# Spline stage rescheduled: the chain that builds the weights, the final sum and the store moved to other buffers and other places in the loop

A Trainium2 kernel in raw Bass, reviewed for correctness before it was run.

## The reference

~~~python
import numpy as np
import jax
import jax.numpy as jnp
def _softmax(x, axis=-1):
    return jax.nn.softmax(x, axis=axis)
def _gelu(x):
    return jax.nn.gelu(x, approximate=True)
def _silu(x):
    return jax.nn.silu(x)
def _sigmoid(x):
    return jax.nn.sigmoid(x)
def _layernorm(x, axis=-1, eps=1e-05):
    m = jnp.mean(x, axis=axis, keepdims=True)
    v = jnp.var(x, axis=axis, keepdims=True)
    return (x - m) / jnp.sqrt(v + eps)
def _scatter_add(tgt, idx, src, axis=0):
    return tgt.at[idx].add(src)
def _segment_sum(src, seg, n):
    return jax.ops.segment_sum(src, seg, n)
kernel_name = 'mk_conv_seq_d2_conv_nchw128_r2_e094ff'
def setup_inputs(seed: int=0):
    np.random.seed(seed)
    _w = jnp.asarray
    def _rec_inputs():
        import jax
        import jax.numpy as jnp
        _gk = jax.random.key(seed)
        x = -0.0003957 + 1 * jax.random.normal(jax.random.fold_in(_gk, 1), (32, 64, 56, 56), jnp.float32)
        return x
    x = _rec_inputs()
    def _L0_conv_setup():
        import jax, jax.numpy as jnp
        import numpy as np
        from jax import lax
        EPS = 1e-05
        def _conv3x3(x, w):
            return lax.conv_general_dilated(x, w, window_strides=(1, 1), padding=((1, 1), (1, 1)), dimension_numbers=('NCHW', 'OIHW', 'NCHW'))
        def _batchnorm(y, gamma, beta):
            mean = jnp.mean(y, axis=(0, 2, 3), keepdims=True)
            var = jnp.var(y, axis=(0, 2, 3), keepdims=True)
            inv = lax.rsqrt(var + EPS)
            return (y - mean) * inv * gamma[None, :, None, None] + beta[None, :, None, None]
        key = jax.random.key(seed)
        k1, k2, k3 = jax.random.split(key, 3)
        N, C, H, W = (32, 64, 56, 56)
        x = jax.random.normal(k1, (N, C, H, W), dtype=jnp.float32)
        w1 = jax.random.normal(k2, (C, C, 3, 3), dtype=jnp.float32) * 0.05
        w2 = jax.random.normal(k3, (C, C, 3, 3), dtype=jnp.float32) * 0.05
        gamma1 = jnp.ones((C,), jnp.float32)
        beta1 = jnp.zeros((C,), jnp.float32)
        gamma2 = jnp.ones((C,), jnp.float32)
        beta2 = jnp.zeros((C,), jnp.float32)
        return {'x': x, 'w1': w1, 'gamma1': gamma1, 'beta1': beta1, 'w2': w2, 'gamma2': gamma2, 'beta2': beta2}
    _L0_conv_all = _L0_conv_setup()
    _L0_conv_in = {k: v for k, v in _L0_conv_all.items() if k in ('w1', 'gamma1', 'beta1', 'w2', 'gamma2', 'beta2')}
    del _L0_conv_all
    def _L1_conv_setup():
        import jax, jax.numpy as jnp
        import numpy as np
        B, C, H, W = (16, 64, 32, 32)
        K, R = (32, 8)
        CLAMP = 1.5
        def _cubic_basis(t):
            t2 = t * t
            t3 = t2 * t
            b0 = (1.0 - 3.0 * t + 3.0 * t2 - t3) / 6.0
            b1 = (4.0 - 6.0 * t2 + 3.0 * t3) / 6.0
            b2 = (1.0 + 3.0 * t + 3.0 * t2 - 3.0 * t3) / 6.0
            b3 = t3 / 6.0
            return (b0, b1, b2, b3)
        key = jax.random.key(seed)
        ks = jax.random.split(key, 7)
        x = jax.random.normal(ks[0], (B, C, H, W), dtype=jnp.float32)
        a = jnp.ones((C,), jnp.float32) + 0.1 * jax.random.normal(ks[1], (C,), jnp.float32)
        b = 0.1 * jax.random.normal(ks[2], (C,), jnp.float32)
        alpha_table = 0.1 * jax.random.normal(ks[3], (K, R), jnp.float32)
        mix = 0.1 * jax.random.normal(ks[4], (C, R), jnp.float32)
        id_gain = jnp.ones((C,), jnp.float32) + 0.1 * jax.random.normal(ks[5], (C,), jnp.float32)
        bias = 0.1 * jax.random.normal(ks[6], (C,), jnp.float32)
        return {'x': x, 'a': a, 'b': b, 'alpha_table': alpha_table, 'mix': mix, 'id_gain': id_gain, 'bias': bias}
    _L1_conv_all = _L1_conv_setup()
    _L1_conv_in = {k: v for k, v in _L1_conv_all.items() if k in ('a', 'b', 'alpha_table', 'mix', 'id_gain', 'bias')}
    del _L1_conv_all
    return {'x': x, 'L0_conv_w1': _L0_conv_in['w1'], 'L0_conv_gamma1': _L0_conv_in['gamma1'], 'L0_conv_beta1': _L0_conv_in['beta1'], 'L0_conv_w2': _L0_conv_in['w2'], 'L0_conv_gamma2': _L0_conv_in['gamma2'], 'L0_conv_beta2': _L0_conv_in['beta2'], 'L1_conv_a': _L1_conv_in['a'], 'L1_conv_b': _L1_conv_in['b'], 'L1_conv_alpha_table': _L1_conv_in['alpha_table'], 'L1_conv_mix': _L1_conv_in['mix'], 'L1_conv_id_gain': _L1_conv_in['id_gain'], 'L1_conv_bias': _L1_conv_in['bias']}
def reference(x, L0_conv_w1, L0_conv_gamma1, L0_conv_beta1, L0_conv_w2, L0_conv_gamma2, L0_conv_beta2, L1_conv_a, L1_conv_b, L1_conv_alpha_table, L1_conv_mix, L1_conv_id_gain, L1_conv_bias):
    import jax
    import jax.numpy as jnp
    def _L0_conv_ref(x, w1, gamma1, beta1, w2, gamma2, beta2):
        import jax, jax.numpy as jnp
        import numpy as np
        from jax import lax
        EPS = 1e-05
        def _conv3x3(x, w):
            return lax.conv_general_dilated(x, w, window_strides=(1, 1), padding=((1, 1), (1, 1)), dimension_numbers=('NCHW', 'OIHW', 'NCHW'))
        def _batchnorm(y, gamma, beta):
            mean = jnp.mean(y, axis=(0, 2, 3), keepdims=True)
            var = jnp.var(y, axis=(0, 2, 3), keepdims=True)
            inv = lax.rsqrt(var + EPS)
            return (y - mean) * inv * gamma[None, :, None, None] + beta[None, :, None, None]
        w1b = w1 + lax.stop_gradient(jnp.sign(w1) - w1)
        w2b = w2 + lax.stop_gradient(jnp.sign(w2) - w2)
        out = jax.nn.relu(_batchnorm(_conv3x3(x, w1b), gamma1, beta1))
        out = _batchnorm(_conv3x3(out, w2b), gamma2, beta2)
        out = out + x
        return jax.nn.relu(out)
    def _L1_conv_ref(x, a, b, alpha_table, mix, id_gain, bias):
        import jax, jax.numpy as jnp
        import numpy as np
        B, C, H, W = (16, 64, 32, 32)
        K, R = (32, 8)
        CLAMP = 1.5
        def _cubic_basis(t):
            t2 = t * t
            t3 = t2 * t
            b0 = (1.0 - 3.0 * t + 3.0 * t2 - t3) / 6.0
            b1 = (4.0 - 6.0 * t2 + 3.0 * t3) / 6.0
            b2 = (1.0 + 3.0 * t + 3.0 * t2 - 3.0 * t3) / 6.0
            b3 = t3 / 6.0
            return (b0, b1, b2, b3)
        x_aff = x * a[None, :, None, None] + b[None, :, None, None]
        x_aff = jnp.clip(x_aff, -CLAMP, CLAMP)
        u = (x_aff + 1.0) * 0.5 * (K - 1)
        i = jnp.floor(u).astype(jnp.int32)
        t = jnp.clip(u - i.astype(u.dtype), 0.0, 1.0)
        i0 = jnp.clip(i - 1, 0, K - 1)
        i1 = jnp.clip(i, 0, K - 1)
        i2 = jnp.clip(i + 1, 0, K - 1)
        i3 = jnp.clip(i + 2, 0, K - 1)
        b0, b1, b2, b3 = _cubic_basis(t)
        spline = alpha_table[i0] * b0[..., None] + alpha_table[i1] * b1[..., None] + alpha_table[i2] * b2[..., None] + alpha_table[i3] * b3[..., None]
        y_nl = jnp.einsum('bchwr,cr->bchw', spline, mix)
        return id_gain[None, :, None, None] * x + y_nl + bias[None, :, None, None]
    def _gn(v, G=32, eps=1e-05):
        B_, C_, H_, W_ = v.shape
        g = v.reshape(B_, G, C_ // G, H_, W_)
        m = jnp.mean(g, axis=(2, 3, 4), keepdims=True)
        s = jnp.var(g, axis=(2, 3, 4), keepdims=True)
        return ((g - m) / jnp.sqrt(s + eps)).reshape(v.shape)
    def _ln_c(v, eps=1e-06):
        m = jnp.mean(v, axis=1, keepdims=True)
        s = jnp.var(v, axis=1, keepdims=True)
        return (v - m) / jnp.sqrt(s + eps)
    def _ln_t(v, eps=1e-05):
        m = jnp.mean(v, axis=-1, keepdims=True)
        s = jnp.var(v, axis=-1, keepdims=True)
        return (v - m) / jnp.sqrt(s + eps)
    def _to_tokens(v):
        B_, C_, H_, W_ = v.shape
        return v.reshape(B_, C_, H_ * W_).transpose(0, 2, 1)
    def _from_tokens(t, like):
        B_, C_, H_, W_ = like.shape
        return t.transpose(0, 2, 1).reshape(B_, C_, H_, W_)
    x = _L0_conv_ref(x, L0_conv_w1, L0_conv_gamma1, L0_conv_beta1, L0_conv_w2, L0_conv_gamma2, L0_conv_beta2)
    x = _L1_conv_ref(x, L1_conv_a, L1_conv_b, L1_conv_alpha_table, L1_conv_mix, L1_conv_id_gain, L1_conv_bias)
    return x
_drawn_inputs = setup_inputs
def setup_inputs(seed=0):
    import zlib
    import numpy as np
    out = dict(_drawn_inputs(seed))
    spreads = {'L0_conv_gamma1': (1.0, 0.2),
     'L0_conv_beta1': (0.0, 0.1),
     'L0_conv_gamma2': (1.0, 0.2),
     'L0_conv_beta2': (0.0, 0.1)}
    factors = {'L1_conv_a': 8.0, 'L1_conv_b': 5.079, 'L1_conv_alpha_table': 3.38, 'L1_conv_mix': 4.061}
    for name, (base, spread) in spreads.items():
        noise = np.random.default_rng([zlib.crc32(name.encode()), seed]).standard_normal(out[name].shape)
        drawn = base * np.exp(spread * noise) if base else spread * noise
        out[name] = jnp.asarray(drawn.astype(out[name].dtype))
    for name, factor in factors.items():
        out[name] = (out[name] * factor).astype(out[name].dtype)
    return out
~~~

## The kernel before

This version passed the check below.

~~~python
from contextlib import ExitStack
import concourse.bass as bass
from concourse import mybir
F32 = mybir.dt.float32
F16 = mybir.dt.float16
BF16 = mybir.dt.bfloat16
ALU = mybir.AluOpType
ACT = mybir.ActivationFunctionType
AX = mybir.AxisListType
N, C, H, W = 32, 64, 56, 56
P = 2 * C
PAIRS = N // 2
PX = H * W
HP, WP = H + 2, W + 2
TAPS = 9
ROWS = 8
TILE = ROWS * W
TILES = H // ROWS
BANK = 512
EPS = 1e-5
SPLIT = 64.0
K = 32
R = 8
CHUNK = PX // 2
CHUNKS = 2 * PAIRS
SUB = CHUNK // 4
MASKS = K // 2
PER_TABLE = MASKS // 4
SHIFT = 192.0
ROUND4 = 1.5 * 2.0 ** 25
GAMMA1, BETA1, GAMMA2, BETA2, SP_A, SP_B, ID_GAIN, BIAS, N_PAR = range(9)
(BN1_S, BN1_B, BN2_S, BN2_B, U_S, U_B, I_B, KAP, NKAP, KAP3, KAP2, NKAP2, C_R4, C_M1, C_1,
 N_CST) = range(16)
def wait_past(eng, sem, count):
    if not isinstance(count, int) or count > 0:
        eng.wait_ge(sem, count)
def in_front(eng, value):
    number = value if not hasattr(value, "offset") else value.offset * 4
    if not isinstance(number, int):
        eng.to_reg(number)
    return value
def prepare(nc, sem, keep, wts, par_dram, mix_t, alpha_t):
    with ExitStack() as ctx:
        def sb(name, shape, dt=F32):
            return ctx.enter_context(nc.sbuf_tensor(name, shape, dt))
        raw = [sb(f"w_raw{n}", [P, TAPS * C]) for n in range(2)]
        below = sb("w_below", [P, TAPS * C])
        signs = sb("w_signs", [P, TAPS * C])
        row_scale = sb("row_scale", [P, 2])
        mix_sb = sb("mix_sb", [R, P])
        alpha_sb = sb("alpha_sb", [R, K])
        ident2 = sb("ident2", [P, C])
        ctl = sb("ctl", [P, K + 4])
        step = sb("step", [P, K])
        dsel = sb("dsel", [P, MASKS])
        dhi16 = sb("dhi16", [P, MASKS], F16)
        dhi = sb("dhi", [P, MASKS])
        dlo = sb("dlo", [P, MASKS])
        amax = sb("amax", [P, 2])
        ps_tab = ctx.enter_context(nc.psum_tensor("ps_tab", [P, BANK], F32))
        par, cst, avg = keep["par"], keep["cst"], keep["avg"]
        loaded = sem("setup_loaded")
        shapes_ready = sem("identity_ready")
        pool_chain = sem("pool_chain")
        table_ready = sem("table_ready")
        chain = sem("prepare_chain")
        block = ctx.enter_context(nc.Block())
        @block.sync
        def _(sp):
            for n in range(2):
                for half in range(2):
                    sp.dma_start(raw[n][half * C:(half + 1) * C, :], wts[n]).then_inc(loaded, 16)
            for half in range(2):
                sp.dma_start(par[half * C:(half + 1) * C, :], par_dram).then_inc(loaded, 16)
                sp.dma_start(mix_sb[:, half * C:(half + 1) * C], mix_t).then_inc(loaded, 16)
            sp.dma_start(alpha_sb[:, :], alpha_t).then_inc(loaded, 16)
        @block.gpsimd
        def _(pool):
            pool.memset(ident2[:, :], 0.0).then_inc(pool_chain, 1)
            pool.memset(avg[:, :], 0.0).then_inc(pool_chain, 1)
            done = 2
            for base in (0, -C):
                pool.wait_ge(pool_chain, done)
                pool.affine_select(out=ident2[:, :], in_=ident2[:, :], compare_op=ALU.not_equal, fill=1.0,
                                   base=base, pattern=[[-1, C]], channel_multiplier=1).then_inc(pool_chain, 1)
                done += 1
            for base in (0, -C, C):
                pool.wait_ge(pool_chain, done)
                pool.affine_select(out=avg[:, :], in_=avg[:, :], compare_op=ALU.not_equal, fill=0.5,
                                   base=base, pattern=[[-1, P]], channel_multiplier=1).then_inc(pool_chain, 1)
                done += 1
            pool.wait_ge(pool_chain, done)
            pool.memset(cst[:, C_R4:C_R4 + 1], ROUND4).then_inc(shapes_ready, 1)
            pool.memset(cst[:, C_M1:C_M1 + 1], -1.0).then_inc(shapes_ready, 1)
            pool.memset(cst[:, C_1:C_1 + 1], 1.0).then_inc(shapes_ready, 1)
        @block.tensor
        def _(pe):
            pe.wait_ge(loaded, 9 * 16)
            pe.matmul(ps_tab[:, 0:K], mix_sb[:, :], alpha_sb[:, :], start=True, stop=True).then_inc(table_ready, 1)
        @block.vector
        def _(dve):
            count = [0]
            def link(ins):
                count[0] += 1
                ins.then_inc(chain, 1)
                dve.wait_ge(chain, count[0])
            for half, col in ((0, 0), (1, 1)):
                link(dve.memset(row_scale[half * C:(half + 1) * C, col:col + 1], SPLIT))
                link(dve.memset(row_scale[half * C:(half + 1) * C, 1 - col:2 - col], 1.0))
            for m in range(MASKS):
                for half in range(2):
                    link(dve.memset(keep["thr"][half * C:(half + 1) * C, m:m + 1], SHIFT + m + half * MASKS))
            dve.wait_ge(loaded, 9 * 16)
            for n in range(2):
                link(dve.tensor_scalar(below[:, :], raw[n][:, :], 0.0, None, ALU.is_lt))
                link(dve.scalar_tensor_tensor(out=signs[:, :], in0=raw[n][:, :], scalar=0.0, in1=below[:, :],
                                              op0=ALU.is_gt, op1=ALU.subtract))
                for part in range(2):
                    link(dve.tensor_scalar(keep["w"][n][part][:, :], signs[:, :], row_scale[:, part:part + 1],
                                           None, ALU.mult))
            dve.wait_ge(table_ready, 1)
            link(dve.tensor_copy(ctl[:, 2:K + 2], ps_tab[:, 0:K]))
            link(dve.tensor_copy(ctl[:, 0:1], ctl[:, 2:3]))
            link(dve.tensor_copy(ctl[:, 1:2], ctl[:, 2:3]))
            link(dve.tensor_copy(ctl[:, K + 2:K + 3], ctl[:, K + 1:K + 2]))
            link(dve.tensor_copy(ctl[:, K + 3:K + 4], ctl[:, K + 1:K + 2]))
            link(dve.tensor_reduce(amax[:, 0:1], ctl[:, :], AX.X, ALU.max, apply_absolute_value=True))
            link(dve.tensor_scalar(amax[:, 0:1], amax[:, 0:1], 1e-30, None, ALU.max))
            link(dve.reciprocal(amax[:, 1:2], amax[:, 0:1]))
            link(dve.tensor_scalar(ctl[:, :], ctl[:, :], amax[:, 1:2], None, ALU.mult))
            link(dve.tensor_copy(keep["first"][:, :], ctl[:, 0:4]))
            link(dve.tensor_tensor(step[:, :], ctl[:, 4:K + 4], ctl[:, 0:K], ALU.subtract))
            link(dve.tensor_copy(dsel[0:C, :], step[0:C, 0:MASKS]))
            link(dve.tensor_copy(dsel[C:P, :], step[C:P, MASKS:K]))
            link(dve.tensor_copy(dhi16[:, :], dsel[:, :]))
            link(dve.tensor_copy(dhi[:, :], dhi16[:, :]))
            link(dve.tensor_tensor(dlo[:, :], dsel[:, :], dhi[:, :], ALU.subtract))
            dve.wait_ge(shapes_ready, 3)
            for m in range(MASKS):
                dve.tensor_scalar(keep["diag"][0][:, m, :], ident2[:, :], dhi[:, m:m + 1], None, ALU.mult)
                dve.tensor_scalar(keep["diag"][1][:, m, :], ident2[:, :], dlo[:, m:m + 1], None, ALU.mult)
            def col(c):
                return cst[:, c:c + 1]
            def pcol(c):
                return par[:, c:c + 1]
            half_k = (K - 1) / 2
            link(dve.tensor_scalar(col(U_S), pcol(SP_A), half_k, None, ALU.mult))
            link(dve.tensor_scalar(col(U_B), pcol(SP_B), 1.0, half_k, ALU.add, ALU.mult))
            link(dve.tensor_scalar(col(I_B), col(U_B), SHIFT - 0.5, None, ALU.add))
            for c, f in ((KAP, 1 / 6), (NKAP, -1 / 6), (KAP3, 1 / 2), (KAP2, 1 / 3), (NKAP2, -1 / 3)):
                link(dve.tensor_scalar(col(c), amax[:, 0:1], f, None, ALU.mult))
def convolution(nc, sem, keep, tag, src, dst, weights, bn_in, bn_out):
    with ExitStack() as ctx:
        def sb(name, shape, dt=F32):
            return ctx.enter_context(nc.sbuf_tensor(name + tag, shape, dt))
        xin = [sb(f"xin{b}", [P, PX]) for b in range(2)]
        split = [[sb(f"split{b}{i}", [P, HP * WP], F16) for i in range(2)] for b in range(2)]
        yout = [sb(f"yout{b}", [P, PX]) for b in range(2)]
        stats = sb("stats", [P, PAIRS * TILES, 6])
        mv = sb("mv", [P, 2])
        mean2 = sb("mean2", [P, 2])
        tmp = sb("tmp", [P, 8])
        acc = ctx.enter_context(nc.psum_tensor("acc" + tag, [P, TILES, BANK], F32))
        ps_mean = ctx.enter_context(nc.psum_tensor("ps_mean" + tag, [P, BANK], F32))
        cst, par, avg = keep["cst"], keep["par"], keep["avg"]
        loaded = [sem(f"x_loaded{tag}{b}") for b in range(2)]
        stored = [sem(f"y_stored{tag}{b}") for b in range(2)]
        borders_clear = sem("borders_clear" + tag)
        normed = sem("normed" + tag)
        hi_done = sem("hi_done" + tag)
        lo_done = sem("lo_done" + tag)
        tile_done = sem("tile_done" + tag)
        evacuated = sem("evacuated" + tag)
        counted = sem("counted" + tag)
        tail = sem("tail" + tag)
        mean_ready = sem("mean_ready" + tag)
        root_ready = sem("root_ready" + tag)
        var_ready = sem("var_ready" + tag)
        block = ctx.enter_context(nc.Block())
        def inner(t):
            return t[:, :].rearrange("p (h w) -> p h w", h=HP)[:, 1:H + 1, 1:W + 1]
        def rows(t):
            return t[:, :].rearrange("p (h w) -> p h w", h=H)
        def rounds(eng, body):
            last = PAIRS // 2 - 1
            body(0, 0)
            with eng.Fori(1, last) as i:
                body(i, None)
            body(last, last)
        @block.sync
        def _(sp):
            for b in range(2):
                sp.dma_start(xin[b][:, :], src[b]).then_inc(loaded[b], 16)
            def body(i, n):
                for b in range(2):
                    j = 2 * i + b
                    if n != PAIRS // 2 - 1:
                        following = in_front(sp, src[j + 2])
                        sp.wait_ge(lo_done, 2 * j + 2)
                        sp.dma_start(xin[b][:, :], following).then_inc(loaded[b], 16)
                    place = in_front(sp, dst[j])
                    sp.wait_ge(evacuated, 2 * j + 2)
                    sp.dma_start(place, yout[b][:, :]).then_inc(stored[b], 16)
            rounds(sp, body)
            for b in range(2):
                sp.wait_ge(stored[b], 16 * (PAIRS // 2))
        @block.scalar
        def _(act):
            def hi_parts(j, b, i, first):
                act.wait_ge(loaded[b], 16 * i + 16)
                if bn_in is not None:
                    act.activation(xin[b][:, :], xin[b][:, :], ACT.Relu, bias=cst[:, bn_in + 1:bn_in + 2],
                                   scale=cst[:, bn_in:bn_in + 1]).then_inc(normed, 1)
                    act.wait_ge(normed, j + 1)
                if first:
                    act.wait_ge(borders_clear, 4)
                else:
                    act.wait_ge(tile_done, TILES * (j - 1))
                for img in range(2):
                    half = slice(img * C, (img + 1) * C)
                    act.activation(inner(split[b][img])[half], rows(xin[b])[half], ACT.Identity,
                                   scale=1.0 / SPLIT).then_inc(hi_done, 1)
            def evacuate(j, b, i, n):
                if n != 0:
                    act.wait_ge(stored[b], 16 * i)
                    act.wait_ge(counted, TILES * (j - 1))
                for part, (lo, hi) in enumerate(((0, 4), (4, TILES))):
                    act.wait_ge(tile_done, TILES * j + hi)
                    act.activation(yout[b][:, lo * TILE:hi * TILE].rearrange("p (t x) -> p t x", x=TILE),
                                   acc[:, lo:hi, 0:TILE], ACT.Copy).then_inc(evacuated, 1)
            hi_parts(0, 0, 0, True)
            def body(i, n):
                hi_parts(2 * i + 1, 1, i, n == 0)
                evacuate(2 * i, 0, i, n)
                if n != PAIRS // 2 - 1:
                    hi_parts(2 * i + 2, 0, i + 1, False)
                evacuate(2 * i + 1, 1, i, n)
            rounds(act, body)
            act.wait_ge(var_ready, 1)
            act.activation(tmp[:, 2:3], tmp[:, 1:2], ACT.Sqrt).then_inc(root_ready, 1)
        @block.vector
        def _(dve):
            for b in range(2):
                for img in range(2):
                    dve.memset(split[b][img][:, :].bitcast(F32), 0.0).then_inc(borders_clear, 1)
            def lo_parts(j, b):
                for img in range(2):
                    dve.wait_ge(hi_done, 2 * j + img + 1)
                    half = slice(img * C, (img + 1) * C)
                    other = slice((1 - img) * C, (2 - img) * C)
                    dve.scalar_tensor_tensor(out=inner(split[b][img])[other], in0=inner(split[b][img])[half],
                                             scalar=-SPLIT, in1=rows(xin[b])[half], op0=ALU.mult,
                                             op1=ALU.add).then_inc(lo_done, 1)
            def count(j, b):
                for t in range(TILES):
                    dve.wait_ge(evacuated, 2 * j + 1 + (t >= 4))
                    dve.bn_stats(stats[:, bass.ds(TILES * j + t, 1), :],
                                 yout[b][:, t * TILE:(t + 1) * TILE]).then_inc(counted, 1)
            lo_parts(0, 0)
            def body(i, n):
                lo_parts(2 * i + 1, 1)
                count(2 * i, 0)
                if n != PAIRS // 2 - 1:
                    lo_parts(2 * i + 2, 0)
                count(2 * i + 1, 1)
            rounds(dve, body)
            steps = [0]
            def link(ins):
                steps[0] += 1
                ins.then_inc(tail, 1)
                dve.wait_ge(tail, steps[0])
            dve.wait_ge(counted, PAIRS * TILES)
            link(dve.bn_aggr(mv[:, :], stats[:, :, :]))
            dve.wait_ge(mean_ready, 1)
            link(dve.tensor_copy(mean2[:, :], ps_mean[:, 0:2]))
            link(dve.tensor_tensor(tmp[:, 0:1], mv[:, 0:1], mean2[:, 0:1], ALU.subtract))
            link(dve.tensor_tensor(tmp[:, 0:1], tmp[:, 0:1], tmp[:, 0:1], ALU.mult))
            link(dve.tensor_scalar(tmp[:, 0:1], tmp[:, 0:1], EPS, None, ALU.add))
            dve.tensor_tensor(tmp[:, 1:2], tmp[:, 0:1], mean2[:, 1:2], ALU.add).then_inc(var_ready, 1)
            dve.wait_ge(root_ready, 1)
            root, r, t = tmp[:, 2:3], tmp[:, 3:4], tmp[:, 4:5]
            link(dve.reciprocal(r, root))
            link(dve.tensor_tensor(t, r, r, ALU.mult))
            link(dve.tensor_tensor(t, t, tmp[:, 1:2], ALU.mult))
            link(dve.tensor_scalar(t, t, -0.5, 1.5, ALU.mult, ALU.add))
            link(dve.tensor_tensor(r, r, t, ALU.mult))
            scale, bias = cst[:, bn_out[0]:bn_out[0] + 1], cst[:, bn_out[0] + 1:bn_out[0] + 2]
            link(dve.tensor_tensor(scale, r, par[:, bn_out[1]:bn_out[1] + 1], ALU.mult))
            link(dve.tensor_tensor(t, mean2[:, 0:1], scale, ALU.mult))
            link(dve.tensor_tensor(bias, par[:, bn_out[1] + 1:bn_out[1] + 2], t, ALU.subtract))
        @block.tensor
        def _(pe):
            def conv(j, b, n):
                for img in range(2):
                    pe.wait_ge(lo_done, 2 * j + img + 1)
                for t in range(TILES):
                    if n != 0 or b != 0:
                        pe.wait_ge(evacuated, 2 * (j - 1) + 1 + (t >= 4))
                    for tap in range(TAPS):
                        dy, dx = divmod(tap, 3)
                        for img in range(2):
                            src_rows = split[b][img][:, :].rearrange("p (h w) -> p h w", h=HP)
                            mm = pe.matmul(acc[img * C:(img + 1) * C, t, 0:TILE],
                                           weights[img][:, tap * C:(tap + 1) * C],
                                           src_rows[:, t * ROWS + dy:t * ROWS + dy + ROWS, dx:dx + W],
                                           start=(tap == 0), stop=(tap == TAPS - 1))
                    mm.then_inc(tile_done, 1)
            def body(i, n):
                for b in range(2):
                    conv(2 * i + b, b, n)
            rounds(pe, body)
            pe.wait_ge(tail, 1)
            pe.matmul(ps_mean[:, 0:2], avg[:, :], mv[:, :], start=True, stop=True).then_inc(mean_ready, 1)
def spline(nc, sem, keep, y2, x, out):
    with ExitStack() as ctx:
        def sb(name, shape, dt=F32):
            return ctx.enter_context(nc.sbuf_tensor(name, shape, dt))
        zbuf = [sb(f"zbuf{b}", [P, CHUNK]) for b in range(2)]
        xbuf = [sb(f"xbuf{b}", [P, CHUNK]) for b in range(2)]
        lin = [sb(f"lin{b}", [P, CHUNK]) for b in range(2)]
        cell = [sb(f"cell{b}", [P, CHUNK], BF16) for b in range(2)]
        cell2 = [sb(f"cell2{b}", [P, 2, CHUNK], BF16) for b in range(2)]
        wgt = [[sb(f"wgt{b}{r}", [P, CHUNK]) for r in range(4)] for b in range(2)]
        mask = [[sb(f"mask{s}{q}", [P, 2, CHUNK], BF16) for q in range(PER_TABLE)] for s in range(2)]
        u = sb("u", [P, CHUNK])
        dist = sb("dist", [P, CHUNK])
        gabs = sb("gabs", [P, CHUNK])
        gsq = sb("gsq", [P, CHUNK])
        godd = sb("godd", [P, CHUNK])
        hodd = sb("hodd", [P, CHUNK])
        hsq = sb("hsq", [P, CHUNK])
        tab = [ctx.enter_context(nc.psum_tensor(f"tab{s}", [P, 4, BANK], F32)) for s in range(2)]
        cst, par, thr, first_ctl = keep["cst"], keep["par"], keep["thr"], keep["first"]
        loaded = [sem(f"yx_loaded{b}") for b in range(2)]
        copied = [sem(f"cell_copied{b}") for b in range(2)]
        stored = [sem(f"out_stored{b}") for b in range(2)]
        sum_ready = sem("sum_ready")
        z_ready = sem("z_ready")
        u_ready = sem("u_ready")
        cell_ready = sem("cell_ready")
        lin_ready = sem("lin_ready")
        clamped = sem("clamped")
        round_ready = sem("round_ready")
        dist_ready = sem("dist_ready")
        sign_ready = sem("sign_ready")
        abs_ready = sem("abs_ready")
        gabs_ready = sem("gabs_ready")
        g_ready = sem("g_ready")
        hsq_ready = sem("hsq_ready")
        h_ready = sem("h_ready")
        odd_ready = sem("odd_ready")
        hodd_ready = sem("hodd_ready")
        even_ready = sem("even_ready")
        f_ready = sem("f_ready")
        hprod_ready = sem("hprod_ready")
        w_ready = sem("w_ready")
        mask_ready = sem("mask_ready")
        tab_ready = sem("tab_ready")
        prod_ready = sem("prod_ready")
        added = sem("added")
        block = ctx.enter_context(nc.Block())
        def cc(c):
            return cst[:, c:c + 1]
        def quarters(t):
            return t[:, :].rearrange("p (q x) -> p q x", q=4)
        def rounds(eng, body, prologue=None):
            def both(j, n):
                for h in range(2):
                    body(j, h, n)
            both(0, 0)
            with eng.Fori(1, PAIRS - 2) as j:
                both(j, None)
            both(PAIRS - 2, PAIRS - 2)
            both(PAIRS - 1, PAIRS - 1)
        def exists(n, h, ahead):
            return n is None or 0 <= 2 * n + h + ahead < CHUNKS
        @block.sync
        def _(sp):
            def part(t, j, b):
                return in_front(sp, t[j][:, b * CHUNK:(b + 1) * CHUNK])
            def load(j, b):
                sp.dma_start(zbuf[b][:, :], part(y2, j, b)).then_inc(loaded[b], 16)
                sp.dma_start(xbuf[b][:, :], part(x, j, b)).then_inc(loaded[b], 16)
            def spread(c, b):
                made = in_front(sp, MASKS * (c - 1))
                sp.wait_ge(cell_ready, c + 1)
                wait_past(sp, mask_ready, made)
                for img in range(2):
                    for half in range(2):
                        sp.dma_start(cell2[b][half * C:(half + 1) * C, img, :],
                                     cell[b][img * C:(img + 1) * C, :]).then_inc(copied[b], 16)
            load(0, 0)
            load(0, 1)
            spread(0, 0)
            sp.wait_ge(lin_ready, 1)
            load(1, 0)
            def body(j, h, n):
                c = 2 * j + h
                if exists(n, h, 1):
                    spread(c + 1, 1 - h)
                if exists(n, h, 3):
                    part(y2, j + 1 + h, 1 - h)
                    sp.wait_ge(lin_ready, c + 2)
                    load(j + 1 + h, 1 - h)
                if exists(n, h, -1):
                    place = part(out, j - 1 + h, 1 - h)
                    sp.wait_ge(added, 4 * c)
                    sp.dma_start(place,
                                 wgt[1 - h][0][:, :]).then_inc(stored[1 - h], 16)
            rounds(sp, body)
            sp.wait_ge(added, 4 * CHUNKS)
            sp.dma_start(out[PAIRS - 1][:, CHUNK:PX], wgt[1][0][:, :]).then_inc(stored[1], 16)
            for b in range(2):
                sp.wait_ge(stored[b], 16 * PAIRS)
        @block.scalar
        def _(act):
            def stage(c, j, b):
                act.wait_ge(sum_ready, c + 1)
                act.activation(zbuf[b][:, :], zbuf[b][:, :], ACT.Relu, bias=cc(BN2_B)).then_inc(z_ready, 1)
                act.wait_ge(z_ready, c + 1)
                wait_past(act, copied[b], 64 * j)
                act.activation(cell[b][:, :], zbuf[b][:, :], ACT.Identity, bias=cc(I_B),
                               scale=cc(U_S)).then_inc(cell_ready, 1)
                wait_past(act, dist_ready, c)
                act.activation(u[:, :], zbuf[b][:, :], ACT.Identity, bias=cc(U_B),
                               scale=cc(U_S)).then_inc(u_ready, 1)
                wait_past(act, added, 4 * (c - 1))
                act.activation(lin[b][:, :], zbuf[b][:, :], ACT.Identity, bias=par[:, BIAS:BIAS + 1],
                               scale=par[:, ID_GAIN:ID_GAIN + 1]).then_inc(lin_ready, 1)
                act.wait_ge(clamped, c + 1)
                act.activation(dist[:, :], u[:, :], ACT.Identity, bias=cc(C_R4)).then_inc(round_ready, 1)
                act.wait_ge(dist_ready, c + 1)
                wait_past(act, w_ready, 4 * c)
                act.activation(hodd[:, :], dist[:, :], ACT.Sign).then_inc(sign_ready, 1)
                act.wait_ge(sign_ready, c + 1)
                act.activation(dist[:, :], dist[:, :], ACT.Abs).then_inc(abs_ready, 1)
                act.wait_ge(abs_ready, c + 1)
                act.activation(gabs[:, :], dist[:, :], ACT.Abs, bias=cc(C_M1)).then_inc(gabs_ready, 1)
                act.activation(gsq[:, :], dist[:, :], ACT.Square, bias=cc(C_M1)).then_inc(g_ready, 1)
                act.activation(godd[:, :], dist[:, :], ACT.Identity, bias=cc(NKAP),
                               scale=cc(KAP)).then_inc(g_ready, 1)
                act.wait_ge(gabs_ready, c + 1)
                act.activation(hsq[:, :], gabs[:, :], ACT.Square, bias=cc(C_1), scale=-1.0).then_inc(hsq_ready, 1)
                act.wait_ge(hsq_ready, c + 1)
                act.activation(hsq[:, :], hsq[:, :], ACT.Identity, bias=cc(KAP3),
                               scale=cc(NKAP)).then_inc(h_ready, 1)
                act.wait_ge(even_ready, c + 1)
                wait_past(act, stored[b], 16 * j)
                act.activation(wgt[b][2][:, :], gsq[:, :], ACT.Identity, bias=cc(KAP),
                               scale=cc(NKAP2)).then_inc(f_ready, 1)
                act.activation(wgt[b][3][:, :], gsq[:, :], ACT.Identity, bias=cc(KAP2),
                               scale=cc(KAP2)).then_inc(f_ready, 1)
            stage(0, 0, 0)
            def body(j, h, n):
                if exists(n, h, 1):
                    stage(2 * j + h + 1, j + h, 1 - h)
            rounds(act, body)
        @block.vector
        def _(dve):
            def add_input(c, j, b):
                dve.wait_ge(loaded[b], 32 * j + 32)
                dve.scalar_tensor_tensor(out=zbuf[b][:, :], in0=zbuf[b][:, :], scalar=cc(BN2_S), in1=xbuf[b][:, :],
                                         op0=ALU.mult, op1=ALU.add).then_inc(sum_ready, 1)
            def clamp_u(c):
                dve.wait_ge(u_ready, c + 1)
                dve.tensor_scalar(u[:, :], u[:, :], -1.0, float(K), ALU.max, ALU.min).then_inc(clamped, 1)
            def distance(c):
                dve.wait_ge(round_ready, c + 1)
                dve.scalar_tensor_tensor(out=dist[:, :], in0=dist[:, :], scalar=cc(C_R4), in1=u[:, :],
                                         op0=ALU.subtract, op1=ALU.subtract).then_inc(dist_ready, 1)
            def parts(c):
                dve.wait_ge(g_ready, 2 * c + 2)
                dve.scalar_tensor_tensor(out=godd[:, :], in0=gsq[:, :], scalar=-3.0, in1=godd[:, :],
                                         op0=ALU.add, op1=ALU.mult).then_inc(odd_ready, 1)
                dve.scalar_tensor_tensor(out=hodd[:, :], in0=gabs[:, :], scalar=-1.0, in1=hodd[:, :],
                                         op0=ALU.add, op1=ALU.mult).then_inc(hodd_ready, 1)
                dve.wait_ge(h_ready, c + 1)
                dve.wait_ge(odd_ready, c + 1)
                dve.scalar_tensor_tensor(out=gsq[:, :], in0=gabs[:, :], scalar=-1.5, in1=gsq[:, :],
                                         op0=ALU.add, op1=ALU.mult).then_inc(even_ready, 1)
            def masks(c, j, b, r):
                if r == 0:
                    dve.wait_ge(copied[b], 64 * j + 64)
                wait_past(dve, tab_ready, 4 * c + r - 1)
                for q in range(PER_TABLE):
                    m = r + 4 * q
                    dve.tensor_scalar(mask[r % 2][q][:, :, :], cell2[b][:, :, :], thr[:, m:m + 1], None,
                                      ALU.is_ge).then_inc(mask_ready, 1)
            def product(c, b, r):
                dve.wait_ge(tab_ready, 4 * c + r + 1)
                dve.wait_ge(w_ready, 4 * c + r + 1)
                dve.scalar_tensor_tensor(out=quarters(wgt[b][r]), in0=tab[r % 2][:, :, 0:SUB],
                                         scalar=first_ctl[:, r:r + 1], in1=quarters(wgt[b][r]),
                                         op0=ALU.add, op1=ALU.mult).then_inc(prod_ready, 1)
            add_input(0, 0, 0)
            clamp_u(0)
            distance(0)
            parts(0)
            def body(j, h, n):
                c = 2 * j + h
                ahead = exists(n, h, 1)
                masks(c, j, h, 0)
                if ahead:
                    add_input(c + 1, j + h, 1 - h)
                if exists(n, h, -1):
                    product(c - 1, 1 - h, 3)
                masks(c, j, h, 1)
                if ahead:
                    clamp_u(c + 1)
                product(c, h, 0)
                masks(c, j, h, 2)
                if ahead:
                    distance(c + 1)
                product(c, h, 1)
                masks(c, j, h, 3)
                if ahead:
                    parts(c + 1)
                product(c, h, 2)
            rounds(dve, body)
            product(CHUNKS - 1, 1, 3)
        @block.gpsimd
        def _(pool):
            def finish(c, b):
                pool.wait_ge(prod_ready, 4 * c + 4)
                pool.wait_ge(added, 4 * c + 2)
                pool.tensor_tensor(wgt[b][0][:, :], wgt[b][0][:, :], wgt[b][3][:, :], ALU.add).then_inc(added, 1)
                pool.wait_ge(added, 4 * c + 3)
                pool.wait_ge(lin_ready, c + 1)
                pool.tensor_tensor(wgt[b][0][:, :], wgt[b][0][:, :], lin[b][:, :], ALU.add).then_inc(added, 1)
            def begin(c, b):
                for r in (1, 2):
                    pool.wait_ge(prod_ready, 4 * c + r + 1)
                    if r == 2:
                        pool.wait_ge(added, 4 * c + 1)
                    pool.tensor_tensor(wgt[b][0][:, :], wgt[b][0][:, :], wgt[b][r][:, :], ALU.add).then_inc(added, 1)
            def combine(c, b):
                w = wgt[b]
                pool.wait_ge(f_ready, 2 * c + 2)
                pool.wait_ge(odd_ready, c + 1)
                pool.tensor_tensor(w[0][:, :], w[2][:, :], godd[:, :], ALU.subtract).then_inc(w_ready, 1)
                pool.wait_ge(hodd_ready, c + 1)
                pool.wait_ge(h_ready, c + 1)
                pool.tensor_tensor(hodd[:, :], hsq[:, :], hodd[:, :], ALU.mult).then_inc(hprod_ready, 1)
                pool.wait_ge(hprod_ready, c + 1)
                pool.tensor_tensor(w[1][:, :], w[3][:, :], hodd[:, :], ALU.subtract).then_inc(w_ready, 1)
                pool.wait_ge(w_ready, 4 * c + 2)
                pool.tensor_tensor(w[2][:, :], w[2][:, :], godd[:, :], ALU.add).then_inc(w_ready, 1)
                pool.tensor_tensor(w[3][:, :], w[3][:, :], hodd[:, :], ALU.add).then_inc(w_ready, 1)
            combine(0, 0)
            def body(j, h, n):
                c = 2 * j + h
                if exists(n, h, -1):
                    finish(c - 1, 1 - h)
                begin(c, h)
                if exists(n, h, 1):
                    combine(c + 1, 1 - h)
            rounds(pool, body)
            finish(CHUNKS - 1, 1)
        @block.tensor
        def _(pe):
            def table(c, r):
                wait_past(pe, prod_ready, 4 * c + r - 1)
                for q in range(PER_TABLE):
                    m = r + 4 * q
                    pe.wait_ge(mask_ready, MASKS * c + PER_TABLE * r + q + 1)
                    for sub in range(4):
                        for part in range(2):
                            for img in range(2):
                                mm = pe.matmul(tab[r % 2][img * C:(img + 1) * C, sub, 0:SUB],
                                               keep["diag"][part][:, m, :],
                                               mask[r % 2][q][:, img, sub * SUB:(sub + 1) * SUB],
                                               start=(q == 0 and part == 0),
                                               stop=(q == PER_TABLE - 1 and part == 1))
                mm.then_inc(tab_ready, 1)
            def body(j, h, n):
                for r in range(4):
                    table(2 * j + h, r)
            rounds(pe, body)
def build(nc, x, w1, w2, par_dram, mix_t, alpha_t, out):
    y1 = nc.dram_tensor("y1_scratch", (PAIRS, P, PX), F32).ap()
    y2 = nc.dram_tensor("y2_scratch", (PAIRS, P, PX), F32).ap()
    x_pairs = x.rearrange("(j a) c h w -> j (a c) (h w)", a=2)
    out_pairs = out.rearrange("(j a) c h w -> j (a c) (h w)", a=2)
    with ExitStack() as ctx:
        def sb(name, shape, dt=F32):
            return ctx.enter_context(nc.sbuf_tensor(name, shape, dt))
        def sem(name):
            return ctx.enter_context(nc.semaphore(name))
        keep = {
            "par": sb("par_sb", [P, N_PAR]),
            "cst": sb("cst", [P, N_CST]),
            "avg": sb("avg", [P, P]),
            "thr": sb("thr", [P, MASKS]),
            "first": sb("first", [P, 4]),
            "w": [[sb(f"w{n}_{i}", [P, TAPS * C], F16) for i in range(2)] for n in range(2)],
            "diag": [sb(f"diag{i}", [P, MASKS, C], F16) for i in range(2)],
        }
        prepare(nc, sem, keep, (w1, w2), par_dram, mix_t, alpha_t)
        convolution(nc, sem, keep, "_1", x_pairs, y1, keep["w"][0], None, (BN1_S, GAMMA1))
        convolution(nc, sem, keep, "_2", y1, y2, keep["w"][1], BN1_S, (BN2_S, GAMMA2))
        spline(nc, sem, keep, y2, x_pairs, out_pairs)
def kernel(x, L0_conv_w1, L0_conv_gamma1, L0_conv_beta1, L0_conv_w2, L0_conv_gamma2, L0_conv_beta2,
           L1_conv_a, L1_conv_b, L1_conv_alpha_table, L1_conv_mix, L1_conv_id_gain, L1_conv_bias):
    import numpy as np
    import concourse.bacc as bacc
    from concourse.bass_utils import run_bass_kernel_spmd
    arrays = {
        "x": np.ascontiguousarray(x),
        "w1": np.ascontiguousarray(np.asarray(L0_conv_w1).transpose(1, 2, 3, 0).reshape(C, TAPS * C)),
        "w2": np.ascontiguousarray(np.asarray(L0_conv_w2).transpose(1, 2, 3, 0).reshape(C, TAPS * C)),
        "par": np.stack([np.asarray(v) for v in (L0_conv_gamma1, L0_conv_beta1, L0_conv_gamma2, L0_conv_beta2,
                                                 L1_conv_a, L1_conv_b, L1_conv_id_gain, L1_conv_bias)], axis=1),
        "mix_t": np.ascontiguousarray(np.asarray(L1_conv_mix).T),
        "alpha_t": np.ascontiguousarray(np.asarray(L1_conv_alpha_table).T),
    }
    nc = bacc.Bacc("TRN2", target_bir_lowering=False, num_devices=1)
    args = [nc.dram_tensor("in_" + name, a.shape, F32, kind="ExternalInput").ap() for name, a in arrays.items()]
    out = nc.dram_tensor("out", (N, C, H, W), F32, kind="ExternalOutput").ap()
    build(nc, *args, out)
    result = run_bass_kernel_spmd(nc, [{"in_" + name: a for name, a in arrays.items()}], core_ids=[0])
    return result.results[0]["out"]
~~~

## The change

The change shortens the critical path of the spline phase by starting each chunk's input sum, ReLU, cell index and cell copy one chunk earlier. `stage` on the scalar engine becomes `begin`, `nearest`, `shapes`, `even_parts` and `linear`, interleaved with finer steps on the vector engine. The even parts now stay in `gabs` and `gsq`, so GpSimd builds all four weights in the order `MADE`, and the final sum goes into `lin`, which is stored in place of `wgt[b][0]`. That frees the weight buffers from waiting for the output DMA.

~~~diff
--- before.py
+++ after.py
@@ -25,8 +25,9 @@
 CHUNKS = 2 * PAIRS
 SUB = CHUNK // 4
 MASKS = K // 2
 PER_TABLE = MASKS // 4
+MADE = (0, 2, 1, 3)
 SHIFT = 192.0
 ROUND4 = 1.5 * 2.0 ** 25
 GAMMA1, BETA1, GAMMA2, BETA2, SP_A, SP_B, ID_GAIN, BIAS, N_PAR = range(9)
 (BN1_S, BN1_B, BN2_S, BN2_B, U_S, U_B, I_B, KAP, NKAP, KAP3, KAP2, NKAP2, C_R4, C_M1, C_1,
@@ -391,70 +392,85 @@
                                      cell[b][img * C:(img + 1) * C, :]).then_inc(copied[b], 16)
             load(0, 0)
             load(0, 1)
             spread(0, 0)
+            spread(1, 1)
             sp.wait_ge(lin_ready, 1)
             load(1, 0)
             def body(j, h, n):
                 c = 2 * j + h
-                if exists(n, h, 1):
-                    spread(c + 1, 1 - h)
+                if exists(n, h, -1):
+                    place = part(out, j - 1 + h, 1 - h)
+                    sp.wait_ge(added, 4 * c)
+                    sp.dma_start(place, lin[1 - h][:, :]).then_inc(stored[1 - h], 16)
+                if exists(n, h, 2):
+                    spread(c + 2, h)
                 if exists(n, h, 3):
                     part(y2, j + 1 + h, 1 - h)
                     sp.wait_ge(lin_ready, c + 2)
                     load(j + 1 + h, 1 - h)
-                if exists(n, h, -1):
-                    place = part(out, j - 1 + h, 1 - h)
-                    sp.wait_ge(added, 4 * c)
-                    sp.dma_start(place,
-                                 wgt[1 - h][0][:, :]).then_inc(stored[1 - h], 16)
             rounds(sp, body)
             sp.wait_ge(added, 4 * CHUNKS)
-            sp.dma_start(out[PAIRS - 1][:, CHUNK:PX], wgt[1][0][:, :]).then_inc(stored[1], 16)
+            sp.dma_start(out[PAIRS - 1][:, CHUNK:PX], lin[1][:, :]).then_inc(stored[1], 16)
             for b in range(2):
                 sp.wait_ge(stored[b], 16 * PAIRS)
         @block.scalar
         def _(act):
-            def stage(c, j, b):
+            def begin(c, j, b):
                 act.wait_ge(sum_ready, c + 1)
                 act.activation(zbuf[b][:, :], zbuf[b][:, :], ACT.Relu, bias=cc(BN2_B)).then_inc(z_ready, 1)
                 act.wait_ge(z_ready, c + 1)
                 wait_past(act, copied[b], 64 * j)
                 act.activation(cell[b][:, :], zbuf[b][:, :], ACT.Identity, bias=cc(I_B),
                                scale=cc(U_S)).then_inc(cell_ready, 1)
-                wait_past(act, dist_ready, c)
                 act.activation(u[:, :], zbuf[b][:, :], ACT.Identity, bias=cc(U_B),
                                scale=cc(U_S)).then_inc(u_ready, 1)
-                wait_past(act, added, 4 * (c - 1))
-                act.activation(lin[b][:, :], zbuf[b][:, :], ACT.Identity, bias=par[:, BIAS:BIAS + 1],
-                               scale=par[:, ID_GAIN:ID_GAIN + 1]).then_inc(lin_ready, 1)
+            def nearest(c):
                 act.wait_ge(clamped, c + 1)
                 act.activation(dist[:, :], u[:, :], ACT.Identity, bias=cc(C_R4)).then_inc(round_ready, 1)
+            def shapes(c):
                 act.wait_ge(dist_ready, c + 1)
+                act.activation(u[:, :], dist[:, :], ACT.Abs).then_inc(abs_ready, 1)
+                act.wait_ge(abs_ready, c + 1)
+                wait_past(act, w_ready, 4 * c - 2)
+                act.activation(gabs[:, :], u[:, :], ACT.Abs, bias=cc(C_M1)).then_inc(gabs_ready, 1)
+                act.activation(godd[:, :], u[:, :], ACT.Identity, bias=cc(NKAP),
+                               scale=cc(KAP)).then_inc(g_ready, 1)
                 wait_past(act, w_ready, 4 * c)
-                act.activation(hodd[:, :], dist[:, :], ACT.Sign).then_inc(sign_ready, 1)
-                act.wait_ge(sign_ready, c + 1)
-                act.activation(dist[:, :], dist[:, :], ACT.Abs).then_inc(abs_ready, 1)
-                act.wait_ge(abs_ready, c + 1)
-                act.activation(gabs[:, :], dist[:, :], ACT.Abs, bias=cc(C_M1)).then_inc(gabs_ready, 1)
-                act.activation(gsq[:, :], dist[:, :], ACT.Square, bias=cc(C_M1)).then_inc(g_ready, 1)
-                act.activation(godd[:, :], dist[:, :], ACT.Identity, bias=cc(NKAP),
-                               scale=cc(KAP)).then_inc(g_ready, 1)
+                act.activation(gsq[:, :], u[:, :], ACT.Square, bias=cc(C_M1)).then_inc(g_ready, 1)
                 act.wait_ge(gabs_ready, c + 1)
                 act.activation(hsq[:, :], gabs[:, :], ACT.Square, bias=cc(C_1), scale=-1.0).then_inc(hsq_ready, 1)
+                act.activation(hodd[:, :], dist[:, :], ACT.Sign).then_inc(sign_ready, 1)
                 act.wait_ge(hsq_ready, c + 1)
                 act.activation(hsq[:, :], hsq[:, :], ACT.Identity, bias=cc(KAP3),
                                scale=cc(NKAP)).then_inc(h_ready, 1)
+            def even_parts(c):
                 act.wait_ge(even_ready, c + 1)
+                act.activation(gabs[:, :], gsq[:, :], ACT.Identity, bias=cc(KAP),
+                               scale=cc(NKAP2)).then_inc(f_ready, 1)
+                act.wait_ge(f_ready, 2 * c + 1)
+                act.activation(gsq[:, :], gsq[:, :], ACT.Identity, bias=cc(KAP2),
+                               scale=cc(KAP2)).then_inc(f_ready, 1)
+            def linear(c, j, b):
                 wait_past(act, stored[b], 16 * j)
-                act.activation(wgt[b][2][:, :], gsq[:, :], ACT.Identity, bias=cc(KAP),
-                               scale=cc(NKAP2)).then_inc(f_ready, 1)
-                act.activation(wgt[b][3][:, :], gsq[:, :], ACT.Identity, bias=cc(KAP2),
-                               scale=cc(KAP2)).then_inc(f_ready, 1)
-            stage(0, 0, 0)
+                act.activation(lin[b][:, :], zbuf[b][:, :], ACT.Identity, bias=par[:, BIAS:BIAS + 1],
+                               scale=par[:, ID_GAIN:ID_GAIN + 1]).then_inc(lin_ready, 1)
+            begin(0, 0, 0)
+            nearest(0)
+            shapes(0)
+            even_parts(0)
+            begin(1, 0, 1)
+            linear(0, 0, 0)
             def body(j, h, n):
+                c = 2 * j + h
                 if exists(n, h, 1):
-                    stage(2 * j + h + 1, j + h, 1 - h)
+                    nearest(c + 1)
+                    shapes(c + 1)
+                    even_parts(c + 1)
+                if exists(n, h, 2):
+                    begin(c + 2, j + 1, h)
+                if exists(n, h, 1):
+                    linear(c + 1, j + h, 1 - h)
             rounds(act, body)
         @block.vector
         def _(dve):
             def add_input(c, j, b):
@@ -467,15 +483,16 @@
             def distance(c):
                 dve.wait_ge(round_ready, c + 1)
                 dve.scalar_tensor_tensor(out=dist[:, :], in0=dist[:, :], scalar=cc(C_R4), in1=u[:, :],
                                          op0=ALU.subtract, op1=ALU.subtract).then_inc(dist_ready, 1)
-            def parts(c):
+            def odd_even(c):
                 dve.wait_ge(g_ready, 2 * c + 2)
                 dve.scalar_tensor_tensor(out=godd[:, :], in0=gsq[:, :], scalar=-3.0, in1=godd[:, :],
                                          op0=ALU.add, op1=ALU.mult).then_inc(odd_ready, 1)
+            def parts(c):
+                dve.wait_ge(h_ready, c + 1)
                 dve.scalar_tensor_tensor(out=hodd[:, :], in0=gabs[:, :], scalar=-1.0, in1=hodd[:, :],
                                          op0=ALU.add, op1=ALU.mult).then_inc(hodd_ready, 1)
-                dve.wait_ge(h_ready, c + 1)
                 dve.wait_ge(odd_ready, c + 1)
                 dve.scalar_tensor_tensor(out=gsq[:, :], in0=gabs[:, :], scalar=-1.5, in1=gsq[:, :],
                                          op0=ALU.add, op1=ALU.mult).then_inc(even_ready, 1)
             def masks(c, j, b, r):
@@ -487,76 +504,72 @@
                     dve.tensor_scalar(mask[r % 2][q][:, :, :], cell2[b][:, :, :], thr[:, m:m + 1], None,
                                       ALU.is_ge).then_inc(mask_ready, 1)
             def product(c, b, r):
                 dve.wait_ge(tab_ready, 4 * c + r + 1)
-                dve.wait_ge(w_ready, 4 * c + r + 1)
+                dve.wait_ge(w_ready, 4 * c + 1 + MADE.index(r))
                 dve.scalar_tensor_tensor(out=quarters(wgt[b][r]), in0=tab[r % 2][:, :, 0:SUB],
                                          scalar=first_ctl[:, r:r + 1], in1=quarters(wgt[b][r]),
                                          op0=ALU.add, op1=ALU.mult).then_inc(prod_ready, 1)
             add_input(0, 0, 0)
             clamp_u(0)
             distance(0)
+            odd_even(0)
             parts(0)
+            add_input(1, 0, 1)
             def body(j, h, n):
                 c = 2 * j + h
                 ahead = exists(n, h, 1)
                 masks(c, j, h, 0)
                 if ahead:
-                    add_input(c + 1, j + h, 1 - h)
+                    clamp_u(c + 1)
                 if exists(n, h, -1):
                     product(c - 1, 1 - h, 3)
                 masks(c, j, h, 1)
                 if ahead:
-                    clamp_u(c + 1)
+                    distance(c + 1)
                 product(c, h, 0)
                 masks(c, j, h, 2)
                 if ahead:
-                    distance(c + 1)
+                    odd_even(c + 1)
                 product(c, h, 1)
                 masks(c, j, h, 3)
                 if ahead:
                     parts(c + 1)
+                if exists(n, h, 2):
+                    add_input(c + 2, j + 1, h)
                 product(c, h, 2)
             rounds(dve, body)
             product(CHUNKS - 1, 1, 3)
         @block.gpsimd
         def _(pool):
-            def finish(c, b):
-                pool.wait_ge(prod_ready, 4 * c + 4)
-                pool.wait_ge(added, 4 * c + 2)
-                pool.tensor_tensor(wgt[b][0][:, :], wgt[b][0][:, :], wgt[b][3][:, :], ALU.add).then_inc(added, 1)
+            def add_up(c, b):
+                w = wgt[b]
+                for r in (1, 2, 3):
+                    pool.wait_ge(prod_ready, 4 * c + r + 1)
+                    if r > 1:
+                        pool.wait_ge(added, 4 * c + r - 1)
+                    pool.tensor_tensor(w[0][:, :], w[0][:, :], w[r][:, :], ALU.add).then_inc(added, 1)
                 pool.wait_ge(added, 4 * c + 3)
                 pool.wait_ge(lin_ready, c + 1)
-                pool.tensor_tensor(wgt[b][0][:, :], wgt[b][0][:, :], lin[b][:, :], ALU.add).then_inc(added, 1)
-            def begin(c, b):
-                for r in (1, 2):
-                    pool.wait_ge(prod_ready, 4 * c + r + 1)
-                    if r == 2:
-                        pool.wait_ge(added, 4 * c + 1)
-                    pool.tensor_tensor(wgt[b][0][:, :], wgt[b][0][:, :], wgt[b][r][:, :], ALU.add).then_inc(added, 1)
+                pool.tensor_tensor(lin[b][:, :], w[0][:, :], lin[b][:, :], ALU.add).then_inc(added, 1)
             def combine(c, b):
                 w = wgt[b]
+                pool.wait_ge(hodd_ready, c + 1)
+                pool.tensor_tensor(hodd[:, :], hsq[:, :], hodd[:, :], ALU.mult).then_inc(hprod_ready, 1)
                 pool.wait_ge(f_ready, 2 * c + 2)
-                pool.wait_ge(odd_ready, c + 1)
-                pool.tensor_tensor(w[0][:, :], w[2][:, :], godd[:, :], ALU.subtract).then_inc(w_ready, 1)
-                pool.wait_ge(hodd_ready, c + 1)
-                pool.wait_ge(h_ready, c + 1)
-                pool.tensor_tensor(hodd[:, :], hsq[:, :], hodd[:, :], ALU.mult).then_inc(hprod_ready, 1)
                 pool.wait_ge(hprod_ready, c + 1)
-                pool.tensor_tensor(w[1][:, :], w[3][:, :], hodd[:, :], ALU.subtract).then_inc(w_ready, 1)
-                pool.wait_ge(w_ready, 4 * c + 2)
-                pool.tensor_tensor(w[2][:, :], w[2][:, :], godd[:, :], ALU.add).then_inc(w_ready, 1)
-                pool.tensor_tensor(w[3][:, :], w[3][:, :], hodd[:, :], ALU.add).then_inc(w_ready, 1)
+                for r, even, odd, op in ((0, gabs, godd, ALU.subtract), (2, gabs, godd, ALU.add),
+                                         (1, gsq, hodd, ALU.subtract), (3, gsq, hodd, ALU.add)):
+                    pool.tensor_tensor(w[r][:, :], even[:, :], odd[:, :], op).then_inc(w_ready, 1)
             combine(0, 0)
             def body(j, h, n):
                 c = 2 * j + h
                 if exists(n, h, -1):
-                    finish(c - 1, 1 - h)
-                begin(c, h)
+                    add_up(c - 1, 1 - h)
                 if exists(n, h, 1):
                     combine(c + 1, 1 - h)
             rounds(pool, body)
-            finish(CHUNKS - 1, 1)
+            add_up(CHUNKS - 1, 1)
         @block.tensor
         def _(pe):
             def table(c, r):
                 wait_past(pe, prod_ready, 4 * c + r - 1)
~~~

## The check

The check is the build for the chip, then a run in the instruction-level simulator with its race detector on. The run must end, and the outputs must be finite and agree with the reference within bounds. The ways it can end:

A. it passes
B. a data race: two accesses to the same memory (SBUF, PSUM or DRAM) that nothing orders, a PSUM bank conflict among them
C. a semaphore race: a wait that different increments can meet, or an increment or clear that is not ordered with a wait and can change what the wait sees
D. deadlock or hang: instructions wait on each other for ever, whether the build finds the cycle, the simulator stops, or the run times out
E. NaN or inf turns up in an output or on the way
F. wrong values: finite, but they differ from the reference by more than the check allows
G. a read of memory that was never written or still holds another tile's data, or an access out of bounds
H. the build refuses the kernel: no space, an operand or instruction that the hardware rules do not allow, or a check of the builder such as low-precision accumulation
I. the chip stops the program with an error

## The review, before the run

Notation: c = 2j+h, buffer b = c mod 2, 32 chunks. "Trip c" is one call of `body`.

**Deadlock, the largest risk of a reorder.**
- Scalar trip c runs `nearest`, `shapes`, `even_parts` for c+1, then `begin(c+2)`, then `linear(c+1)`. `linear(c+1)` waits for the store of c-1.
- That store is now first in SP's trip c. It needs `added` 4c, from `add_up(c-1)`, which needs `product(c-1,3)` early in vector trip c and `linear(c-1)` from scalar trip c-2. No cycle.
- SP's `spread(c+2)` needs `begin(c+2)` and `mask_ready` 16(c+1), both reached in trip c. `load(c+3)` needs `linear(c+1)`, whose store SP has already issued.
- `add_input(c+2)` in vector trip c needs the load issued in SP trip c-1, whose conditions all lie in trip c-1.
- `odd_even(c+1)` needs `w_ready` 4c+4 through `shapes`. That is `combine(c)` in GpSimd trip c-1.
- Prologue: the vector engine does `add_input(1)` after `parts(0)`, the scalar engine `begin(1)` after `even_parts(0)`, and SP `spread(1, 1)`, then `load(1, 0)` after `linear(0)`. It closes.
- Tail: `exists(n, h, 2)` stops at c=29 and `exists(n, h, 3)` at c=28. Chunks 30 and 31 are each spread and loaded once.

**Weight counts.** GpSimd writes w0, w2, w1, w3. `4 * c + 1 + MADE.index(r)` gives 4c+1, 4c+3, 4c+2, 4c+4 for r = 0..3, which matches. `wait_past(act, w_ready, 4 * c - 2)` equals 4(c-1)+2: w0 and w2 of the previous chunk, the only weights that read `gabs` and `godd`, are done. `gsq`, `hsq` and `hodd` wait for 4c.

**`u`**, now also the buffer for |dist|. `u = Abs(dist)` follows `dist_ready`, so the clamp, the rounding and `distance` have finished with it. The next write, in `begin`, lost its `dist_ready` wait. It follows `even_ready`, which follows `h_ready`, issued after every scalar read of `u`.

**`dist`**: the later `Sign` read also precedes `h_ready`, so the next `nearest` cannot overtake it.

**`gabs`** is overwritten in `even_parts` after `even_ready`. Both vector reads (`hodd`, then `gsq`) come no later than that instruction in order, and the scalar read is covered by `hsq_ready`.

**`hodd`**: nothing waits on `sign_ready` now, but `parts` waits for `h_ready`, which a later scalar instruction raises. The old code relied on the same in-order completion when it read `gabs` behind `g_ready`.

**`godd`** into GpSimd: the explicit `odd_ready` wait is gone. `f_ready` 2c+2 follows `even_ready`, and `parts` waits for `odd_ready` before that.

**`gsq` in place**: `act.wait_ge(f_ready, 2 * c + 1)` orders the two scalar operations, and `odd_ready` orders the vector write after the read.

**`wgt[b]`, the least trusted place.** `combine(c+1)` overwrites buffers that `add_up(c-1)` read on the same engine, and no store wait lies between. `pool.wait_ge(hprod_ready, c + 1)` closes it: the `hodd` product was issued after the last add, so its completion implies that the add completed. The last vector write, `product(c-1,3)`, was waited for through `prod_ready` 4c.

**`lin[b]`**: scalar write after `stored[b]` 16j, GpSimd update after `lin_ready` c+1, DMA read after `added` 4c for chunk c-1. The tail stores `lin[1]` after 128.

**`zbuf`, `xbuf`**: `load(c+3)` follows `lin_ready` c+2, so `linear(c+1)`, the last reader of that buffer, is done.

**`cell`, `cell2`**: `begin(c+2)` waits for `copied[h]` 64(j+1), so chunk c's four copies have landed. `spread(c+2)` follows all masks of c.

**DMA semaphores**: on `loaded`, `copied` and `stored` the next group is issued only after waiters on the previous group have passed, so no partial counts mix.

**PSUM and PE**: `table`, the mask waits and the order of products are unchanged.

**Space**: no buffer, semaphore or operand shape is added.

**Numerics**: the formulas and the order of addition are the same. `Sign` still sees signed `dist`, and `hsq` reads `gabs` before it is reused. No read precedes its first write.

Chances: A 88%, B 5%, C 1%, D 3%, E 0.5%, F 1%, G 0.5%, H 0.5%, I 0.5%.
Forecast: A

## The result

The version passed the check.

## Which parts matter

Each of these was run through the same check:

- the change without its part at lines 523 to 558 (from `def finish(c, b):`) of the kernel before: read memory that it had not written, or went out of bounds ("RuntimeError: Attempt to read data for sbuf tensor wgt02 (id: 68) accessed memory that's potentially conflicting with /   - yout1_2 (line 156, ")

## Why

The run with a part left out decides one point. With lines 523 to 558 of the GpSimd block left as they were, the simulator stops on a read of `wgt02`. By the name `wgt{b}{r}` that is `wgt[0][2]`, and the message calls the memory potentially conflicting with `yout1_2`, by its name a buffer of the second convolution.

The old `combine` begins with `pool.tensor_tensor(w[0][:, :], w[2][:, :], godd[:, :], ALU.subtract)`, so `w[2]` is an input. The scalar engine used to fill it. After the change `even_parts` puts that value in `gabs` and nothing fills `wgt[b][2]` beforehand. In code order the first such read is `combine(0, 0)`. The new `combine` reads only `gabs`, `gsq`, `godd`, `hsq` and `hodd`, and all four weights are outputs.

The rest rests on reading the code; the slips below were not run.

**`hodd` and `hsq`.** `Sign` now writes `hodd` after `gsq` has raised the second `g_ready`, so `g_ready` no longer covers it. The new `combine` also drops its own `h_ready` wait. Both orders hang on `dve.wait_ge(h_ready, c + 1)` now standing first in `parts`. `h_ready` is raised by a scalar instruction after `Sign`, and `hodd_ready` is raised after that wait, so it carries `hsq` to GpSimd. With the wait in its old place, below the `hodd` operation, the vector engine could read `hodd` before `Sign` wrote it, and GpSimd could read `hsq` too early.

**Weight counts.** GpSimd makes w0, w2, w1, w3, and `4 * c + 1 + MADE.index(r)` waits for 4c+1, 4c+3, 4c+2, 4c+4. The old `4 * c + r + 1` would let `product` for r = 1 pass at 4c+2, with w1 not yet made.

**`gabs` and `godd`.** `wait_past(act, w_ready, 4 * c - 2)` equals 4(c-1)+2, when w0 and w2 of the previous chunk exist. In the old making order that count would have meant w0 and w1, and w2 would still have needed both buffers.

**Store before load on SP.** `linear(c+1)` waits for the store of chunk c-1 in the same buffer, and `load` of chunk c+3 waits for `lin_ready` c+2, which `linear(c+1)` raises. In SP's trip c the store now precedes the load. In the old order, at c = 1, SP would stand at `sp.wait_ge(lin_ready, c + 2)` for count 3. That needs `linear(2)`, which waits for `stored[0]` to reach 16, from a store later in SP's own trip. Neither could move.

**`u`.** `begin` lost its `dist_ready` wait. For chunk c+2 it runs after `even_parts(c+1)`, whose `even_ready` wait follows every vector access to `u` for c+1; the scalar accesses precede the instruction that raises `h_ready`, and `even_ready` follows `h_ready`.

**`wgt[b]`.** `combine(c+1)` follows `add_up(c-1)` on GpSimd. The wait `pool.wait_ge(hprod_ready, c + 1)` is met by an operation issued after the last add. The store reads `lin`, so no DMA still reads `wgt`.

The pass covers the whole new schedule. No run isolates the scalar, vector, SP or `MADE` edits, so it is not shown which of their waits are strictly needed.

## On a chip

The pass gives no time on a chip: by the Trainium skill's SBUF page a vector operation with two SBUF inputs and a GpSimd operation that reads SBUF contend for a shared port, the later one to issue waiting for the earlier to finish, and the new schedule has many of both, so the gain is open. The orders carried by a later instruction's semaphore, such as `Sign` behind `h_ready`, rest on in-order completion within one engine; the skill's PSUM page calls the ScalarE, VectorE and GpSimd queues strict FIFO, and no chip run is shown.

## The review in hindsight

The forecast of A was right. The deciding step was following the scalar, vector, GpSimd and SP engines trip by trip and finding a remaining signal for the removed waits it named: `h_ready` for `hodd`, `even_ready` for `u`, `f_ready` for `godd`, `hprod_ready` for `wgt[b]`. It also saw that the load's condition holds because "whose store SP has already issued", which is the order the deadlock question turns on.

Two gaps are real, though neither changed the answer. The closing line "No read precedes its first write" was stated without listing buffers. The run with a part left out fails in just that class: `wgt[b][2]` and `wgt[b][3]` went from inputs of `combine` to outputs only. Naming the first writer of each operand of `combine` would have supported the line.

The review noted that the `odd_ready` wait in `combine` was gone, but not that the `h_ready` wait there was gone as well. That one is covered because `parts` now waits for `h_ready` before it raises `hodd_ready`.

## What to carry to other kernels

When an intermediate value moves to another buffer, list for every engine who writes each operand first; the producer and the consumer must change together, as the failing read of `wgt02` shows. When a wait is dropped, name the later semaphore that now implies it, and check that the wait inside that chain stands before the increment it must cover. When production order changes, recompute every numeric wait on that semaphore.
